# A change to a kernel

A Trainium2 kernel in raw Bass. Each change is traced through the code before it is run; then its result is given, and at the end why.

## The inputs

From the reference program:

~~~python
kernel_name = 'mk_xattn_ffn_d1_seqx_r4_3669d0'
~~~

The reference program's inputs, by name, type and shape:

~~~text
x: float32 [2, 512, 1024]
ctx_4096: float32 [2, 1024, 1024]
L0_xattn_x1_scale: float32 [1]
L0_xattn_x1_zp: float32 [1]
L0_xattn_x2_scale: float32 [1]
L0_xattn_x2_zp: float32 [1]
L0_ffn_W_base: float32 [1024, 1024]
L0_ffn_b_base: float32 [1024]
L0_ffn_W_router: float32 [8, 1024]
L0_ffn_A_stack: float32 [8, 16, 1024]
L0_ffn_B_stack: float32 [8, 1024, 16]
~~~

## The kernel

This version passes the check below. Parts that the changes do not touch are left out, as marked.

~~~python
from contextlib import ExitStack
import concourse.bass as bass
from concourse import mybir
P = 128
ALU = mybir.AluOpType
ACT = mybir.ActivationFunctionType
AX = mybir.AxisListType
F32 = mybir.dt.float32
F32R = mybir.dt.float32r
F16 = mybir.dt.float16
BF16 = mybir.dt.bfloat16
U8 = mybir.dt.uint8
I32 = mybir.dt.int32
U32 = mybir.dt.uint32
OFFSET = 1024.0
OFFSET_PAIR = 0x64006400
MIDDLE = 128.0
EPS = 1e-5
Y_SCALE = 1024.0
W_TOP = 16384.0
FLOOR = 1e-30
EXPONENT = 0x7F800000
RSQRT_SEED = float(0x5F3759DF)
SCALING = 2.0
def xattn_ffn(nc, x, ctx_kv, quant, w_t, bias, ar_t, b_t, out):
    B, S, D = x.shape
    T = B * S // P
    K = D // P
    ER = b_t.shape[0]
    EX = 8
    RANK = ER // EX
    AR = ar_t.shape[1] // K
    H = 512
# ... lines 34 to 39 stand in the diff
    x_tiles = x.rearrange("b (t p) d -> (b t) p d", p=P)
    out_tiles = out.rearrange("b (t p) d -> (b t) p d", p=P)
    ctx_tiles = ctx_kv.rearrange("b (k p) n -> (b k) p n", p=P)
    w_tiles = w_t.rearrange("(k p) n -> k p n", p=P)
    with ExitStack() as stack:
        def sb(name, shape, dt):
            return stack.enter_context(nc.sbuf_tensor(name, shape, dt))
        def sem(name):
            return stack.enter_context(nc.semaphore(name))
        xs = sb("xs", [P, T, D], F32)
        stage = sb("stage", [P, RING, D], F32)
        a2 = sb("a2", [P, N, D], F16)
        a1 = sb("a1", [P, T, D], F16)
        a1_t = sb("a1_t", [P, 4, K, P], F16)
        corr = sb("corr", [P, B, D], F32)
        bias_sb = sb("bias_sb", [P, D], F32)
        b_raw = sb("b_raw", [P, D], F32)
        w_hi = sb("w_hi", [P, K, D], F16)
        w_lo = sb("w_lo", [P, K, D], F16)
        ar_raw = sb("ar_raw", [P, K, AR], F32)
# ... lines 60 to 66 left out
        junk = sb("junk", [P, 2, D], BF16)
        hc = sb("hc", [P, ER], F32)
        hct_hi = sb("hct_hi", [P, P], F32R)
        hct_lo = sb("hct_lo", [P, P], F32R)
        ident = sb("ident", [P, P], F32)
        ident16 = sb("ident16", [P, P], F16)
        ones16 = sb("ones16", [P, 3 * P], F16)
        ones_b = sb("ones_b", [P, P], BF16)
        diag = sb("diag", [P, 3, P], BF16)
        expert_i = sb("expert_i", [P, EX], I32)
        expert = sb("expert", [P, EX], F32)
# ... lines 78 to 82 left out
        mvy = sb("mvy", [P, T, 2], F32)
        mvx = sb("mvx", [P, T, 2], F32)
        bnx = sb("bnx", [P, T, 2, 6], F32)
# ... lines 86 to 95 stand in the diff
        rowsum = sb("rowsum", [P, T], F32)
        row_term = sb("row_term", [P, T], F32)
        y_scale = sb("y_scale", [P, T], F32)
        y_bias = sb("y_bias", [P, T], F32)
# ... lines 100 to 104 left out
        c2 = sb("c2", [P, EX], F32)
        cw = sb("cw", [P, EX], F32)
        ps = stack.enter_context(nc.psum_tensor("ps", [P, 8, H], F32))
# ... lines 108 to 127 stand in the diff
        stage_in = [sem(f"stage_in{r}") for r in range(RING)]
        ar_in, b_in, bias_in = sem("ar_in"), sem("b_in"), sem("bias_in")
        stored = sem("stored")
        ident_ready, iota_ready, ident16_ready, ones_ready = (sem(n) for n in ("ident_ready", "iota_ready",
                                                                              "ident16_ready", "ones_ready"))
        a1_filled, a1_rest_filled, a2_first_filled, a2_filled = sem("a1_filled"), sem("a1_rest_filled"), sem("a2_first_filled"), sem("a2_filled")
        consts_ready = sem("consts_ready")
        vec_step = sem("vec_step")
        x_scaled, x_measured, x_quantised = (sem(n) for n in ("x_scaled", "x_measured", "x_quantised"))
# ... lines 137 to 148 stand in the diff
        y_scaled, y_ready, y_transposed = sem("y_scaled"), sem("y_ready"), sem("y_transposed")
        first_half_hi, first_half_lo = sem("first_half_hi"), sem("first_half_lo")
        yt_hi_ready, yt_lo_ready = sem("yt_hi_ready"), sem("yt_lo_ready")
        ar_done = sem("ar_done")
# ... lines 153 to 195 stand in the diff
            for i, (start, end) in enumerate(LAST_PIECES):
                sp.wait_ge(out_summed, T + i)
                sp.dma_start(out_tiles[T - 1][:, start:end], xs[:, T - 1, start:end]).then_inc(stored, 16)
            sp.wait_ge(stored, 16 * (T - 1 + len(LAST_PIECES)))
        @block.gpsimd
        def _(pool):
# ... lines 202 to 204 left out
            def then(ins):
                steps[0] += 1
                ins.then_inc(pool_step, 1)
                pool.wait_ge(pool_step, steps[0])
# ... lines 209 to 217 left out
            def scale_x(first, last):
                w = slice(first, last)
                pool.wait_ge(x_measured, last)
                inverse = inverse_roots(mvx, w)
                then(nc.gpsimd.tensor_scalar(q_scale[:, w], inverse, inv_s[:, 0:1], None, ALU.mult))
# ... lines 223 to 236 stand in the diff
                                    base=0, pattern=[[-1, P]], channel_multiplier=1).then_inc(ident_ready, 1)
            then(nc.gpsimd.memset(minus_half[:, :], -0.5))
            fill(a2[:, 4:8, :]).then_inc(a2_filled, 1)
            nc.gpsimd.iota(expert_i[:, :], pattern=[[1, EX]], base=0, channel_multiplier=0).then_inc(iota_ready, 1)
            fill(a1[:, 4:8, :]).then_inc(a1_rest_filled, 1)
            fill(a2[:, 8:16, :]).then_inc(a2_filled, 1)
# ... lines 243 to 253 stand in the diff
                if n < 4:
# ... lines 255 to 261 stand in the diff
                act.wait_ge(colsum_done, b + 1)
                nc.scalar.activation(corr[:, b, :].rearrange("p (h n) -> p h n", h=NH),
                                     ps[:, COLSUM_BANK:COLSUM_BANK + NH, :], ACT.Identity,
                                     bias=col_bias, scale=col_scale).then_inc(corr_ready, 1)
            def sum_row(t):
                act.wait_ge(x_quantised, t + 1)
                act.wait_ge(peaks_act, PEAKS)
                if t >= 2:
                    act.wait_ge(rows_summed, t - 1)
                nc.scalar.activation(junk[:, t % 2, :], a1[:, t, :], ACT.Copy, bias=-OFFSET - MIDDLE,
                                     accum_out=rowsum[:, t:t + 1]).then_inc(rows_summed, 1)
            def peaks_ar():
                act.wait_ge(ar_in, 16)
                nc.scalar.activation(junk[:, 0, :].rearrange("p (k c) -> p k c", k=K), ar_raw[:, :, 0:ER], ACT.Abs,
# ... lines 276 to 294 stand in the diff
                act.wait_ge(b_in, 16)
# ... lines 296 to 303 stand in the diff
                act.wait_ge(y_transposed, 1)
                for h, ready in ((0, first_half_hi), (1, yt_hi_ready)):
                    nc.scalar.activation(yt_hi[:, 0, h * K // 2:(h + 1) * K // 2, :].rearrange("p k c -> p (k c)"),
                                         ps[:, YT_BANKS.start + h, :], ACT.Copy).then_inc(ready, 1)
            def split_yt(t):
                act.wait_ge(y_transposed, t + 1)
                nc.scalar.activation(yt_hi[:, t % 2, :, :].rearrange("p (h k) c -> p h (k c)", h=2),
                                     ps[:, YT_BANKS, :], ACT.Copy).then_inc(yt_hi_ready, 1)
            def gate_weight(t):
                act.wait_ge(gate_diff, t + 1)
# ... lines 314 to 362 stand in the diff
        @block.vector
        def _(dve):
            steps = [0]
            def then(ins):
# ... lines 367 to 377 stand in the diff
            def statistics_x(t):
                dve.wait_ge(x0_half if t == 0 else x_in[t], 16)
                nc.vector.bn_stats(bnx[:, t, 0, :], xs[:, t, 0:H])
                dve.wait_ge(x_in[t], 16)
                then(nc.vector.bn_stats(bnx[:, t, 1, :], xs[:, t, H:D]))
                nc.vector.bn_aggr(mvx[:, t, :], bnx[:, t, :, :].rearrange("p a b -> p (a b)")).then_inc(x_measured, 1)
# ... lines 384 to 402 left out
            def quantise_x(t):
                if t == 4:
                    dve.wait_ge(a1_rest_filled, 1)
                dve.wait_ge(x_scaled, t + 1)
                nc.vector.tensor_scalar(low_bytes(a1[:, t, :]), xs[:, t, :], q_scale[:, t:t + 1],
                                        q_bias[:, t:t + 1], ALU.mult, ALU.add).then_inc(x_quantised, 1)
            def take_a1t(t):
                dve.wait_ge(a1_transposed, t + 1)
                if t >= 4:
                    dve.wait_ge(stage1_done, t - 3)
                nc.vector.tensor_scalar(a1_t[:, t % 4, :, :].rearrange("p k c -> p (k c)"),
                                        ps[:, a1_bank(t), :].bitcast(F16), minus_centre, None,
                                        ALU.add).then_inc(a1t_ready, 1)
            def sum_x1(t):
                dve.wait_ge(stage1_done, t + 1)
                dve.wait_ge(x_quantised, t + 1)
                nc.vector.scalar_tensor_tensor(
                    out=xs[:, t, :].rearrange("p (h n) -> p h n", h=NH),
# ... lines 421 to 465 stand in the diff
                                               in1=w_hi[:, k, :], op0=ALU.mult,
                                               op1=ALU.subtract).then_inc(w_lo_ready, 1)
            def split_b():
                dve.wait_ge(b_hi_ready, 1)
                nc.vector.tensor_tensor(b_lo[:, :], b_raw[:, :], b_hi[:, :].bitcast(F32),
                                        ALU.subtract).then_inc(b_lo_ready, 1)
            def split_first_yt():
                for h, hi_ready, lo_ready in ((0, first_half_hi, first_half_lo), (1, yt_hi_ready, yt_lo_ready)):
                    part = (slice(None), 0, slice(h * K // 2, (h + 1) * K // 2))
                    dve.wait_ge(hi_ready, 1)
                    nc.vector.tensor_tensor(yt_lo[part].rearrange("p k c -> p (k c)"), ps[:, YT_BANKS.start + h, :],
                                            yt_hi[part].rearrange("p k c -> p (k c)"),
                                            ALU.subtract).then_inc(lo_ready, 1)
            def split_yt(t):
                def halves(a):
                    return a.rearrange("p (h k) c -> p h (k c)", h=2)
                dve.wait_ge(yt_hi_ready, t + 1)
# ... lines 483 to 489 stand in the diff
                                        ALU.subtract).then_inc(gate_diff, 1)
                then(nc.vector.max_index(top_i[:, :], top[:, :], logits))
# ... lines 492 to 494 left out
                then(nc.vector.reciprocal(gate[:, 3:4], gate[:, 2:3]))
                nc.vector.tensor_scalar(c1[:, :], expert[:, :], top_f[:, 0:1], gate[:, 3:4], ALU.is_equal, ALU.mult)
                then(nc.vector.tensor_scalar(gate[:, 4:5], gate[:, 1:2], gate[:, 3:4], None, ALU.mult))
# ... lines 498 to 519 stand in the diff
                nc.vector.scalar_tensor_tensor(
                    out=xs[:, t, :].rearrange("p (h n) -> p h n", n=H),
                    in0=ps[:, OUT_BANK[t % 2]:OUT_BANK[t % 2] + NH, :], scalar=w_undo,
                    in1=xs[:, t, :].rearrange("p (h n) -> p h n", n=H),
# ... lines 524 to 531 stand in the diff
            nc.vector.reciprocal(inv_s[:, 0:1], prm[:, 0:1])
            nc.vector.reciprocal(inv_s[:, 2:3], prm[:, 2:3]).then_inc(consts_ready, 1)
# ... lines 534 to 540 left out
            nc.vector.tensor_scalar(row_shift, centre_1, MIDDLE, -float(D), ALU.subtract, ALU.mult)
            then(nc.vector.tensor_scalar(row_scale, z2c, s12, -1.0, ALU.mult, ALU.mult))
# ... lines 543 to 550 stand in the diff
            statistics_x(1)
            take_a1t(0)
            statistics_x(2)
# ... lines 554 to 616 stand in the diff
                dve.wait_ge(out_done, T + start // H)
                nc.vector.scalar_tensor_tensor(
                    out=xs[:, last, start:end],
                    in0=ps[:, OUT_BANK[1] + start // H, start % H:start % H + end - start],
                    scalar=w_undo, in1=xs[:, last, start:end],
# ... lines 622 to 631 stand in the diff
                last.then_inc(a1_transposed, 1)
            def column_sums(b, k):
                pe.wait_ge(ctx_ready, b * K + k + 1)
                for h in range(NH):
                    last = nc.tensor.matmul(ps[:, COLSUM_BANK + h, :], ones16[:, 0:P],
                                            a2[:, b * K + k, h * H:(h + 1) * H], start=k == 0, stop=k == K - 1)
                if k == K - 1:
                    last.then_inc(colsum_done, 1)
            def product(t, k):
                n = t // TB * K + k
                pe.wait_ge(ctx_ready, n + 1)
                for h in range(NH):
                    last = nc.tensor.matmul(ps[:, s1_bank(t) + h, :], a1_t[:, t % 4, k, :],
# ... lines 645 to 650 stand in the diff
                for k in range(K):
                    last = nc.tensor.transpose(ps[:, bank + k // 4, (k % 4) * P:(k % 4 + 1) * P],
                                               y[:, k * P:(k + 1) * P], ident[:, :])
# ... lines 654 to 662 stand in the diff
                    nc.tensor.matmul(dst, yt_hi[:, p, k, :], ar_lo[:, k, :], start=False, stop=False)
                    last = nc.tensor.matmul(dst, yt_lo[:, p, k, :], ar_hi[:, k, :], start=False, stop=k == K - 1)
                last.then_inc(ar_done, 1)
            def lora(t, halves=range(NH), stop=False):
                pe.wait_ge(hct_lo_ready, t + 1)
                for part, rhs in ((hct_hi, b_hi), (hct_hi, b_lo), (hct_lo, b_hi)):
                    for h in halves:
                        ins = nc.tensor.matmul(ps[:, OUT_BANK[t % 2] + h, :], part[:, :], rhs[:, h * H:(h + 1) * H],
# ... lines 671 to 748 stand in the diff
            last = T - 1
            pe.wait_ge(yt_lo_ready, T)
            narrow(last)
            pe.wait_ge(out_summed, last - 1)
# ... lines 753 to 758 left out
def kernel(x, ctx_4096, L0_xattn_x1_scale, L0_xattn_x1_zp, L0_xattn_x2_scale, L0_xattn_x2_zp,
# ... lines 760 to 763 left out
    D = x.shape[-1]
    experts, rank, _ = L0_ffn_A_stack.shape
# ... lines 766 to 783 left out
~~~

## The check

Each version is built for the chip and then run in the instruction-level simulator with its race detector on. The run must end, and the outputs must be finite and agree with the reference within bounds. A version can fail by a data race, a semaphore race, a deadlock, NaN or inf, wrong values, a read of memory that it has not written, or a refusal by the build. The simulator fills memory that was never written with NaN and refuses most reads of bytes that still belong to an earlier tile. The race detector takes semaphore waits and drains, with what follows from them, as order. Queue order serves between TensorE's matmuls and transposes, except in the row-tile case below; on another engine it does not order a compute instruction's write after an earlier compute instruction's read, whatever the distance. It also counts as data races, when nothing orders them, two engines on one PSUM bank and 32-partition quadrant, reads included; two matmuls from different row tiles of one tiling mode into one bank and quadrant; and two Pool instructions in which different Q7 cores both read or both write the same 16 partitions, the cores being counted from each operand's start partition. A wait on an engine's compute instruction covers its earlier compute instructions. Most reads of SBUF or PSUM bytes last written under another tensor's name are refused, padding included.

## Change 1, to the kernel above

~~~diff
--- before.py
+++ after.py
@@ -34,6 +34,7 @@
     NH = D // H
     N = B * K
     WARM_UP = 24
+    KEEP_WARM = (2, 5, 3)
     RING = 8
     TB = T // B
     assert ER == P and AR == ER + EX and NH == 2 and K == RING and T == 8 and B == 2
@@ -86,10 +87,11 @@
         rsx = sb("rsx", [P, 5, T], F32)
         minus_half = sb("minus_half", [P, T], F32)
         root = sb("root", [P, 3, T], F32)
-        peak = sb("peak", [P, 2 + K], F32)
+        peak = sb("peak", [P, 2 + K // 2], F32)
         top_w = sb("top_w", [P, 1], F32)
         power = sb("power", [P, 3], F32)
         scale = sb("scale", [P, 3], F32)
+        root_scale = sb("root_scale", [P, 3], F32)
         ar_undo = sb("ar_undo", [P, 1], F32)
         q_scale = sb("q_scale", [P, T], F32)
         q_bias = sb("q_bias", [P, T], F32)
@@ -108,20 +110,21 @@
         (s12, d1, z2c, col_scale, col_bias, row_scale, row_shift, centre_1, minus_centre, den_scale,
          w_undo, ratio) = (con[:, i:i + 1] for i in range(12))
         def s1_bank(t):
-            return 2 * (t % 2)
+            return 2 * (t % 2) if t < TB else 6
         def a1_bank(t):
-            return 4 + t % 2
+            return 4 + t % 2 if t < TB else 3
         def low_bytes(tile):
             return tile.bitcast(U8)[:, 0:2 * D:2]
+        def ar_cols(t, first, last):
+            return slice(2 * P * (t % 2) + first, 2 * P * (t % 2) + last)
         COLSUM_BANK = 6
-        PEAK_BANK = 6
-        PEAK_W_BANK = 4
+        WARM_BANK = 5
+        PEAK_BANK = 4
         YT_BANKS = slice(6, 8)
-        OUT_BANK = [0, 4]
+        OUT_BANK = [4, 0]
         AR_BANK = 2
-        HCT = slice(256, 256 + P)
         LAST_PIECES = ((0, H), (H, H + H // 2), (H + H // 2, D))
-        PEAKS = 2 + K
+        PEAKS = 2 + K // 2
         quant_in = sem("quant_in")
         x0_half = sem("x0_half")
         x_in = [sem(f"x_in{t}") for t in range(T)]
@@ -137,12 +140,11 @@
         a1_transposed, a1t_ready = sem("a1_transposed"), sem("a1t_ready")
         ctx_ready = sem("ctx_ready")
         stage1_done, x1_summed = sem("stage1_done"), sem("x1_summed")
-        colsum_done, corr_ready, x1_ready = sem("colsum_done"), sem("corr_ready"), sem("x1_ready")
+        colsum_done, corr_ready = sem("colsum_done"), sem("corr_ready")
+        x1_ready, x1_pool_ready = sem("x1_ready"), sem("x1_pool_ready")
         rows_summed = sem("rows_summed")
-        ar_diag_ready, ar_peaks_done = sem("ar_diag_ready"), sem("ar_peaks_done")
-        ar_scale_ready, ar_hi_ready, ar_lo_ready = sem("ar_scale_ready"), sem("ar_hi_ready"), sem("ar_lo_ready")
-        peaks_act = sem("peaks_act")
-        w_diag_ready, w_peaks_done, w_scale_ready = sem("w_diag_ready"), sem("w_peaks_done"), sem("w_scale_ready")
+        peaks_act, diag_ready, peaks_done = sem("peaks_act"), sem("diag_ready"), sem("peaks_done")
+        scale_ready, ar_hi_ready, ar_lo_ready = sem("scale_ready"), sem("ar_hi_ready"), sem("ar_lo_ready")
         w_hi_ready, w_lo_ready = sem("w_hi_ready"), sem("w_lo_ready")
         b_hi_ready, b_lo_ready = sem("b_hi_ready"), sem("b_lo_ready")
         y_measured, pool_step = sem("y_measured"), sem("pool_step")
@@ -153,43 +155,45 @@
         gate_diff, gate_exp, hc_ready = sem("gate_diff"), sem("gate_exp"), sem("hc_ready")
         hc_transposed, hct_hi_ready, hct_lo_ready = sem("hc_transposed"), sem("hct_hi_ready"), sem("hct_lo_ready")
         out_done, bias_added, out_summed = sem("out_done"), sem("bias_added"), sem("out_summed")
-        def staged(n):
-            return stage_in[n % RING], 16 * (n // RING + 1)
+        def ctx_staged(n):
+            return stage_in[n % RING], 16 if n < K else 48
+        def w_staged(k):
+            return stage_in[k], 32
         block = stack.enter_context(nc.Block())
         @block.sync
         def _(sp):
             def load_x(t):
                 sp.dma_start(xs[:, t, :], x_tiles[t]).then_inc(x_in[t], 16)
-            def load_staged(n):
-                if n >= RING:
-                    sp.wait_ge(ctx_ready, n - RING + 1)
-                src = ctx_tiles[n] if n < N else w_tiles[n - N]
-                sp.dma_start(stage[:, n % RING, :], src).then_inc(stage_in[n % RING], 16)
+            def load_ctx(n):
+                if n >= K:
+                    sp.wait_ge(w_lo_ready, n - K + 1)
+                sp.dma_start(stage[:, n % RING, :], ctx_tiles[n]).then_inc(stage_in[n % RING], 16)
+            def load_w(k):
+                sp.wait_ge(ctx_ready, k + 1)
+                sp.dma_start(stage[:, k, :], w_tiles[k]).then_inc(stage_in[k], 16)
             sp.dma_start(xs[:, 0, 0:H], x_tiles[0][:, 0:H]).then_inc(x0_half, 16)
             sp.dma_start(xs[:, 0, H:D], x_tiles[0][:, H:D]).then_inc(x_in[0], 16)
             for n in range(3):
-                load_staged(n)
+                load_ctx(n)
             load_x(1)
-            load_staged(3)
-            load_staged(4)
+            load_ctx(3)
+            load_ctx(4)
             load_x(2)
-            load_staged(5)
-            load_staged(6)
+            load_ctx(5)
+            load_ctx(6)
             load_x(3)
-            load_staged(7)
+            load_ctx(7)
+            sp.dma_start(ar_raw[:, :, :].rearrange("p k c -> p (k c)"), ar_t).then_inc(ar_in, 16)
+            for k in range(K):
+                load_w(k)
             load_x(4)
+            sp.dma_start(b_raw[:, :], b_t).then_inc(b_in, 16)
+            sp.dma_start(bias_sb[:, :], bias.partition_broadcast(P)).then_inc(bias_in, 16)
             load_x(5)
-            for n in range(8, 12):
-                load_staged(n)
             load_x(6)
             load_x(7)
-            for n in range(12, N):
-                load_staged(n)
-            sp.dma_start(ar_raw[:, :, :].rearrange("p k c -> p (k c)"), ar_t).then_inc(ar_in, 16)
-            for n in range(N, N + K):
-                load_staged(n)
-            sp.dma_start(b_raw[:, :], b_t).then_inc(b_in, 16)
-            sp.dma_start(bias_sb[:, :], bias.partition_broadcast(P)).then_inc(bias_in, 16)
+            for n in range(K, N):
+                load_ctx(n)
             for t in range(T - 1):
                 sp.wait_ge(out_summed, t + 1)
                 sp.dma_start(out_tiles[t], xs[:, t, :]).then_inc(stored, 16)
@@ -223,14 +227,32 @@
                 then(nc.gpsimd.tensor_tensor(root[:, 2, w], mvx[:, w, 0], q_scale[:, w], ALU.mult))
                 nc.gpsimd.tensor_scalar(q_bias[:, w], root[:, 2, w], -1.0, prm[:, 1:2], ALU.mult,
                                         ALU.add).then_inc(x_scaled, last - first)
-            def scale_y(first, last):
-                w = slice(first, last)
-                pool.wait_ge(y_measured, last)
+            def scale_y(t):
+                w = slice(t, t + 1)
+                pool.wait_ge(y_measured, t + 1)
                 inverse = inverse_roots(mvy, w)
                 then(nc.gpsimd.tensor_scalar(y_scale[:, w], inverse, Y_SCALE, None, ALU.mult))
                 then(nc.gpsimd.tensor_tensor(root[:, 2, w], mvy[:, w, 0], y_scale[:, w], ALU.mult))
-                nc.gpsimd.tensor_scalar(y_bias[:, w], root[:, 2, w], -1.0, None,
-                                        ALU.mult).then_inc(y_scaled, last - first)
+                nc.gpsimd.tensor_scalar(y_bias[:, w], root[:, 2, w], -1.0, None, ALU.mult).then_inc(y_scaled, 1)
+            def make_y(t):
+                pool.wait_ge(y_scaled, t + 1)
+                if t > 0:
+                    pool.wait_ge(y_transposed, t)
+                nc.gpsimd.tensor_scalar(y[:, :], xs[:, t, :], y_scale[:, t:t + 1], y_bias[:, t:t + 1], ALU.mult,
+                                        ALU.add).then_inc(y_ready, 1)
+            def add_corr(t):
+                pool.wait_ge(x1_summed, t + 1)
+                pool.wait_ge(corr_ready, t // TB + 1)
+                nc.gpsimd.tensor_tensor(xs[:, t, :], xs[:, t, :], corr[:, t // TB, :],
+                                        ALU.add).then_inc(x1_pool_ready, 1)
+            def add_bias(t):
+                pool.wait_ge(rows_summed, t + 1)
+                then(nc.gpsimd.tensor_scalar(row_term[:, t:t + 1], rowsum[:, t:t + 1], row_shift, row_scale,
+                                             ALU.add, ALU.mult))
+                pool.wait_ge(y_ready, t + 1)
+                pool.wait_ge(bias_in, 16)
+                then(nc.gpsimd.tensor_scalar(xs[:, t, :], xs[:, t, :], 1.0, row_term[:, t:t + 1], ALU.mult, ALU.add))
+                nc.gpsimd.tensor_tensor(xs[:, t, :], xs[:, t, :], bias_sb[:, :], ALU.add).then_inc(bias_added, 1)
             nc.gpsimd.memset(ident[:, :], 0.0).then_inc(ident_ready, 1)
             pool.wait_ge(ident_ready, 1)
             nc.gpsimd.affine_select(out=ident[:, :], in_=ident[:, :], compare_op=ALU.not_equal, fill=1.0,
@@ -243,11 +265,25 @@
             pool.wait_ge(consts_ready, 1)
             scale_x(1, 2)
             scale_x(2, 4)
-            scale_x(4, 6)
-            scale_x(6, 8)
-            scale_y(0, 2)
+            scale_y(0)
+            make_y(0)
+            scale_y(1)
+            make_y(1)
+            add_corr(2)
+            add_corr(3)
+            scale_y(2)
+            add_bias(0)
+            scale_x(4, 5)
+            scale_y(3)
+            add_bias(1)
             for t in range(2, T):
-                scale_y(t, t + 1)
+                if 3 <= t < T - 1:
+                    scale_y(t + 1)
+                add_bias(t)
+                if t + 3 < T:
+                    scale_x(t + 3, t + 4)
+                if t + 2 < T:
+                    add_corr(t + 2)
         @block.scalar
         def _(act):
             def quantise_ctx(n):
@@ -255,7 +291,7 @@
                     act.wait_ge(a2_first_filled, n // 2 + 1)
                 elif n in (4, 8):
                     act.wait_ge(a2_filled, n // 4)
-                act.wait_ge(*staged(n))
+                act.wait_ge(*ctx_staged(n))
                 nc.scalar.activation(low_bytes(a2[:, n, :]), stage[:, n % RING, :], ACT.Identity,
                                      bias=prm[:, 3:4], scale=inv_s[:, 2:3]).then_inc(ctx_ready, 1)
             def make_corr(b):
@@ -276,19 +312,19 @@
                                      accum_out=peak[:, 0:1]).then_inc(peaks_act, 1)
                 nc.scalar.activation(junk[:, 1, 0:K * EX].rearrange("p (k c) -> p k c", k=K), ar_raw[:, :, ER:AR],
                                      ACT.Abs, accum_out=peak[:, 1:2]).then_inc(peaks_act, 1)
-            def peak_w(k):
-                act.wait_ge(*staged(N + k))
-                act.wait_ge(peaks_act, k + 1)
-                nc.scalar.activation(junk[:, k % 2, :], stage[:, k, :], ACT.Abs,
-                                     accum_out=peak[:, 2 + k:3 + k]).then_inc(peaks_act, 1)
+            def peak_of_two_w(i):
+                act.wait_ge(*w_staged(2 * i))
+                act.wait_ge(*w_staged(2 * i + 1))
+                act.wait_ge(peaks_act, i + 2)
+                nc.scalar.activation(junk[:, :, :], stage[:, 2 * i:2 * i + 2, :], ACT.Abs,
+                                     accum_out=peak[:, 2 + i:3 + i]).then_inc(peaks_act, 1)
             def split_ar():
-                act.wait_ge(ar_scale_ready, 1)
+                act.wait_ge(scale_ready, 1)
                 for cols, i in ((slice(0, ER), 0), (slice(ER, AR), 1)):
                     nc.scalar.activation(ar_hi[:, :, cols], ar_raw[:, :, cols], ACT.Identity,
                                          scale=scale[:, i:i + 1]).then_inc(ar_hi_ready, 1)
             def split_w(k):
-                act.wait_ge(*staged(N + k))
-                act.wait_ge(w_scale_ready, 1)
+                act.wait_ge(scale_ready, 1)
                 nc.scalar.activation(w_hi[:, k, :], stage[:, k, :], ACT.Identity,
                                      scale=scale[:, 2:3]).then_inc(w_hi_ready, 1)
             def split_b():
@@ -296,8 +332,7 @@
                 nc.scalar.activation(b_hi[:, :], b_raw[:, :], ACT.Copy).then_inc(b_hi_ready, 1)
             def make_y(t):
                 act.wait_ge(y_scaled, t + 1)
-                if t > 0:
-                    act.wait_ge(y_transposed, t)
+                act.wait_ge(y_transposed, t)
                 nc.scalar.activation(y[:, :], xs[:, t, :], ACT.Identity, bias=y_bias[:, t:t + 1],
                                      scale=y_scale[:, t:t + 1]).then_inc(y_ready, 1)
             def split_first_yt():
@@ -314,49 +349,43 @@
                 nc.scalar.activation(gate[:, 1:2], gate[:, 0:1], ACT.Exp, scale=ar_undo[:, 0:1]).then_inc(gate_exp, 1)
             def split_hct(t):
                 act.wait_ge(hc_transposed, t + 1)
-                nc.scalar.activation(hct_hi[:, :], ps[:, AR_BANK, HCT], ACT.Copy).then_inc(hct_hi_ready, 1)
+                nc.scalar.activation(hct_hi[:, :], ps[:, AR_BANK, ar_cols(t, 0, P)], ACT.Copy).then_inc(hct_hi_ready, 1)
             act.dma_start(prm[:, :], quant.partition_broadcast(P)).then_inc(quant_in, 16)
             act.wait_ge(ones_ready, 1)
             nc.scalar.activation(gate[:, 0:1], ones16[:, 0:1], ACT.Copy)
             act.wait_ge(quant_in, 16)
             act.wait_ge(consts_ready, 1)
-            for n in range(8):
+            for n in range(K):
                 quantise_ctx(n)
+            peaks_ar()
             act.wait_ge(consts_ready, 2)
             make_corr(0)
-            for n in range(8, N):
+            for i in range(K // 2):
+                peak_of_two_w(i)
+            split_first_yt()
+            for k in range(K):
+                split_w(k)
+            split_yt(1)
+            split_ar()
+            split_b()
+            for n in range(K, K + 6):
                 quantise_ctx(n)
-            peaks_ar()
-            for k in range(4):
-                peak_w(k)
+            gate_weight(0)
+            for n in range(K + 6, N):
+                quantise_ctx(n)
+            split_hct(0)
+            make_y(2)
+            gate_weight(1)
+            sum_row(0)
+            split_yt(2)
+            split_hct(1)
             make_corr(1)
-            peak_w(4)
-            make_y(0)
-            for k in range(5, K):
-                peak_w(k)
-            split_ar()
-            split_first_yt()
-            split_w(0)
-            split_w(1)
-            split_w(2)
-            make_y(1)
-            split_w(3)
-            split_w(4)
-            split_w(5)
-            gate_weight(0)
-            split_w(6)
-            split_w(7)
-            split_b()
-            split_yt(1)
-            split_hct(0)
-            sum_row(0)
             sum_row(1)
-            for t in range(1, T):
+            for t in range(2, T):
+                gate_weight(t)
                 if t + 1 < T:
                     make_y(t + 1)
-                gate_weight(t)
-                if t + 1 < T:
-                    sum_row(t + 1)
+                sum_row(t)
                 split_hct(t)
                 if t + 1 < T:
                     split_yt(t + 1)
@@ -367,11 +396,14 @@
                 steps[0] += 1
                 ins.then_inc(vec_step, 1)
                 dve.wait_ge(vec_step, steps[0])
+            def add_corr(t):
+                dve.wait_ge(x1_summed, t + 1)
+                dve.wait_ge(corr_ready, 1)
+                nc.vector.tensor_tensor(xs[:, t, :], xs[:, t, :], corr[:, 0, :], ALU.add).then_inc(x1_ready, 1)
+                dve.wait_ge(x1_ready, t + 1)
             def statistics_y(t):
-                dve.wait_ge(x1_summed, t + 1)
-                dve.wait_ge(corr_ready, t // TB + 1)
-                nc.vector.tensor_tensor(xs[:, t, :], xs[:, t, :], corr[:, t // TB, :], ALU.add).then_inc(x1_ready, 1)
-                dve.wait_ge(x1_ready, t + 1)
+                if t >= 2:
+                    dve.wait_ge(x1_pool_ready, t - 1)
                 nc.vector.bn_stats(bny[:, t, 0, :], xs[:, t, 0:H])
                 then(nc.vector.bn_stats(bny[:, t, 1, :], xs[:, t, H:D]))
                 nc.vector.bn_aggr(mvy[:, t, :], bny[:, t, :, :].rearrange("p a b -> p (a b)")).then_inc(y_measured, 1)
@@ -421,45 +453,30 @@
                     in0=ps[:, s1_bank(t):s1_bank(t) + 2, :], scalar=s12,
                     in1=xs[:, t, :].rearrange("p (h n) -> p h n", h=NH),
                     op0=ALU.mult, op1=ALU.add).then_inc(x1_summed, 1)
-            def spread(peaks, i):
-                return nc.vector.tensor_scalar(diag[:, i, :], ident16[:, :], peaks, None, ALU.mult)
-            def to_powers(first, last):
-                some = slice(first, last)
-                then(nc.vector.tensor_scalar(power[:, some], power[:, some], FLOOR, None, ALU.max))
-                then(nc.vector.tensor_scalar(power[:, some].bitcast(I32), power[:, some].bitcast(I32), EXPONENT, None,
+            def spread_peaks():
+                dve.wait_ge(peaks_act, PEAKS)
+                then(nc.vector.tensor_reduce(top_w[:, :], peak[:, 2:PEAKS], AX.X, ALU.max))
+                for i, peaks in enumerate((peak[:, 0:1], peak[:, 1:2], top_w[:, :])):
+                    nc.vector.tensor_scalar(diag[:, i, :], ident16[:, :], peaks, None, ALU.mult).then_inc(diag_ready, 1)
+            def make_scales():
+                dve.wait_ge(peaks_done, 1)
+                then(nc.vector.tensor_reduce(power[:, :], ps[:, PEAK_BANK, 0:3 * P].rearrange("p (g n) -> p g n", g=3),
+                                             AX.X, ALU.max))
+                then(nc.vector.tensor_scalar(power[:, :], power[:, :], FLOOR, None, ALU.max))
+                then(nc.vector.tensor_scalar(power[:, :].bitcast(I32), power[:, :].bitcast(I32), EXPONENT, None,
                                              ALU.bitwise_and))
-                then(nc.vector.reciprocal(scale[:, some], power[:, some]))
-            def peaks_ar():
-                dve.wait_ge(peaks_act, 2)
-                spread(peak[:, 0:1], 0)
-                spread(peak[:, 1:2], 1).then_inc(ar_diag_ready, 1)
-            def scale_ar():
-                dve.wait_ge(ar_peaks_done, 1)
-                then(nc.vector.tensor_reduce(power[:, 0:2], ps[:, PEAK_BANK, 0:2 * P].rearrange("p (g n) -> p g n", g=2),
-                                             AX.X, ALU.max))
-                to_powers(0, 2)
+                then(nc.vector.reciprocal(root_scale[:, :], power[:, :]))
+                nc.vector.tensor_scalar(scale[:, :], root_scale[:, :], W_TOP, None, ALU.mult).then_inc(scale_ready, 1)
                 nc.vector.tensor_scalar(ar_undo[:, :], power[:, 1:2], 1.0 / (W_TOP * Y_SCALE), None, ALU.mult)
-                then(nc.vector.tensor_scalar(ratio, scale[:, 0:1], 1.0 / SCALING, None, ALU.mult))
-                nc.vector.tensor_scalar(scale[:, 0:2], scale[:, 0:2], W_TOP, None, ALU.mult).then_inc(ar_scale_ready, 1)
-                dve.wait_ge(ar_scale_ready, 1)
+                then(nc.vector.tensor_scalar(ratio, root_scale[:, 0:1], 1.0 / SCALING, None, ALU.mult))
+                nc.vector.tensor_scalar(w_undo, power[:, 2:3], 1.0 / (W_TOP * Y_SCALE), None, ALU.mult)
+                then(nc.vector.tensor_scalar(den_scale, power[:, 2:3], ratio, None, ALU.mult))
             def split_ar():
                 dve.wait_ge(ar_hi_ready, 2)
                 for cols, i in ((slice(0, ER), 0), (slice(ER, AR), 1)):
                     nc.vector.scalar_tensor_tensor(out=ar_lo[:, :, cols], in0=ar_raw[:, :, cols],
                                                    scalar=scale[:, i:i + 1], in1=ar_hi[:, :, cols],
                                                    op0=ALU.mult, op1=ALU.subtract).then_inc(ar_lo_ready, 1)
-            def peaks_w():
-                dve.wait_ge(peaks_act, PEAKS)
-                then(nc.vector.tensor_reduce(top_w[:, :], peak[:, 2:2 + K], AX.X, ALU.max))
-                spread(top_w[:, :], 2).then_inc(w_diag_ready, 1)
-            def scale_w():
-                dve.wait_ge(w_peaks_done, 1)
-                then(nc.vector.tensor_reduce(power[:, 2:3], ps[:, PEAK_W_BANK, 0:P], AX.X, ALU.max))
-                to_powers(2, 3)
-                nc.vector.tensor_scalar(w_undo, power[:, 2:3], 1.0 / (W_TOP * Y_SCALE), None, ALU.mult)
-                nc.vector.tensor_scalar(den_scale, power[:, 2:3], ratio, None, ALU.mult)
-                nc.vector.tensor_scalar(scale[:, 2:3], scale[:, 2:3], W_TOP, None, ALU.mult).then_inc(w_scale_ready, 1)
-                dve.wait_ge(w_scale_ready, 1)
             def split_w(k):
                 dve.wait_ge(w_hi_ready, k + 1)
                 nc.vector.scalar_tensor_tensor(out=w_lo[:, k, :], in0=stage[:, k, :], scalar=scale[:, 2:3],
@@ -483,7 +500,7 @@
                 nc.vector.tensor_tensor(halves(yt_lo[:, t % 2, :, :]), ps[:, YT_BANKS, :],
                                         halves(yt_hi[:, t % 2, :, :]), ALU.subtract).then_inc(yt_lo_ready, 1)
             def gate_tile(t):
-                logits = ps[:, AR_BANK, ER:AR]
+                logits = ps[:, AR_BANK, ar_cols(t, ER, AR)]
                 dve.wait_ge(ar_done, t + 1)
                 then(nc.vector.max(top[:, :], logits))
                 nc.vector.tensor_scalar(gate[:, 0:1], top[:, 1:2], top[:, 0:1], None,
@@ -498,22 +515,16 @@
                 then(nc.vector.tensor_scalar(c2[:, :], expert[:, :], top_f[:, 1:2], gate[:, 4:5],
                                              ALU.is_equal, ALU.mult))
                 then(nc.vector.tensor_tensor(cw[:, :], c1[:, :], c2[:, :], ALU.add))
+                if t > 0:
+                    dve.wait_ge(hc_transposed, t)
                 nc.vector.tensor_tensor(hc[:, :].rearrange("p (e r) -> p e r", e=EX),
-                                        ps[:, AR_BANK, 0:ER].rearrange("p (e r) -> p e r", e=EX),
+                                        ps[:, AR_BANK, ar_cols(t, 0, ER)].rearrange("p (e r) -> p e r", e=EX),
                                         cw[:, :].unsqueeze(2).to_broadcast([P, EX, RANK]),
                                         ALU.mult).then_inc(hc_ready, 1)
             def split_hct(t):
                 dve.wait_ge(hct_hi_ready, t + 1)
-                nc.vector.tensor_tensor(hct_lo[:, :], ps[:, AR_BANK, HCT], hct_hi[:, :].bitcast(F32),
+                nc.vector.tensor_tensor(hct_lo[:, :], ps[:, AR_BANK, ar_cols(t, 0, P)], hct_hi[:, :].bitcast(F32),
                                         ALU.subtract).then_inc(hct_lo_ready, 1)
-            def add_bias(t):
-                dve.wait_ge(rows_summed, t + 1)
-                then(nc.vector.tensor_scalar(row_term[:, t:t + 1], rowsum[:, t:t + 1], row_shift, row_scale,
-                                             ALU.add, ALU.mult))
-                dve.wait_ge(y_ready, t + 1)
-                dve.wait_ge(bias_in, 16)
-                nc.vector.scalar_tensor_tensor(out=xs[:, t, :], in0=xs[:, t, :], scalar=row_term[:, t:t + 1],
-                                               in1=bias_sb[:, :], op0=ALU.add, op1=ALU.add).then_inc(bias_added, 1)
             def sum_out(t):
                 dve.wait_ge(out_done, t + 1)
                 dve.wait_ge(bias_added, t + 1)
@@ -524,8 +535,11 @@
                     op0=ALU.mult, op1=ALU.add).then_inc(out_summed, 1)
             nc.vector.memset(ones16[:, :], 1.0).then_inc(ones_ready, 1)
             nc.vector.memset(ones_b[:, :], 1.0).then_inc(ones_ready, 1)
-            for tile, first, filled in ((a2, 0, a2_first_filled), (a1, 0, a1_filled), (a2, 2, a2_first_filled),
-                                        (a1, 2, a1_filled)):
+            nc.vector.memset(a2[:, 0:2, :].rearrange("p t d -> p (t d)").bitcast(U32),
+                             OFFSET_PAIR).then_inc(a2_first_filled, 1)
+            dve.wait_ge(ident_ready, 2)
+            nc.vector.tensor_copy(ident16[:, :], ident[:, :]).then_inc(ident16_ready, 1)
+            for tile, first, filled in ((a1, 0, a1_filled), (a2, 2, a2_first_filled), (a1, 2, a1_filled)):
                 nc.vector.memset(tile[:, first:first + 2, :].rearrange("p t d -> p (t d)").bitcast(U32),
                                  OFFSET_PAIR).then_inc(filled, 1)
             dve.wait_ge(quant_in, 16)
@@ -543,8 +557,6 @@
             then(nc.vector.tensor_scalar(col_scale, d1, s12, None, ALU.mult))
             nc.vector.tensor_scalar(col_bias, col_scale, z2c, -float(D), ALU.mult, ALU.mult).then_inc(consts_ready, 1)
             dve.wait_ge(a1_filled, 2)
-            dve.wait_ge(ident_ready, 2)
-            nc.vector.tensor_copy(ident16[:, :], ident[:, :]).then_inc(ident16_ready, 1)
             statistics_x(0)
             scale_first_x()
             quantise_x(0)
@@ -554,63 +566,56 @@
             quantise_x(1)
             statistics_x(3)
             take_a1t(1)
+            dve.wait_ge(iota_ready, 1)
+            nc.vector.tensor_copy(expert[:, :], expert_i[:, :])
             sum_x1(0)
             quantise_x(2)
             take_a1t(2)
+            add_corr(0)
+            statistics_y(0)
             quantise_x(3)
-            statistics_x(4)
-            statistics_x(5)
             sum_x1(1)
             take_a1t(3)
+            sum_x1(2)
+            spread_peaks()
+            make_scales()
+            split_first_yt()
+            add_corr(1)
+            statistics_y(1)
+            sum_x1(3)
+            for k in range(4):
+                split_w(k)
+            split_yt(1)
+            split_ar()
+            for k in range(4, K):
+                split_w(k)
+            statistics_y(2)
+            gate_tile(0)
+            split_b()
+            statistics_x(4)
+            split_hct(0)
+            statistics_y(3)
+            gate_tile(1)
             quantise_x(4)
-            quantise_x(5)
-            sum_x1(2)
-            take_a1t(4)
-            statistics_x(6)
-            statistics_x(7)
-            sum_x1(3)
-            statistics_y(0)
-            statistics_y(1)
-            quantise_x(6)
-            quantise_x(7)
-            take_a1t(5)
-            peaks_ar()
-            sum_x1(4)
-            take_a1t(6)
-            scale_ar()
-            sum_x1(5)
-            peaks_w()
-            scale_w()
-            take_a1t(7)
-            sum_x1(6)
-            split_first_yt()
-            split_w(0)
-            split_w(1)
-            sum_x1(7)
-            split_w(2)
-            split_ar()
-            split_w(3)
-            split_w(4)
-            dve.wait_ge(iota_ready, 1)
-            then(nc.vector.tensor_copy(expert[:, :], expert_i[:, :]))
-            gate_tile(0)
-            split_w(5)
-            statistics_y(2)
-            split_w(6)
-            split_w(7)
-            split_b()
-            split_yt(1)
-            split_hct(0)
-            add_bias(0)
-            for t in range(1, T):
+            split_yt(2)
+            split_hct(1)
+            sum_out(0)
+            for t in range(2, T):
                 gate_tile(t)
+                if t + 2 < T:
+                    take_a1t(t + 2)
                 sum_out(t - 1)
+                if t + 3 < T:
+                    statistics_x(t + 3)
+                if t + 2 < T:
+                    sum_x1(t + 2)
                 split_hct(t)
-                add_bias(t)
+                if t + 3 < T:
+                    quantise_x(t + 3)
+                if t + 1 < T:
+                    split_yt(t + 1)
                 if t + 2 < T:
                     statistics_y(t + 2)
-                if t + 1 < T:
-                    split_yt(t + 1)
             last = T - 1
             dve.wait_ge(bias_added, T)
             for start, end in LAST_PIECES:
@@ -622,10 +627,15 @@
                     op0=ALU.mult, op1=ALU.add).then_inc(out_summed, 1)
         @block.tensor
         def _(pe):
+            def keep_warm(n):
+                for _ in range(n):
+                    nc.tensor.matmul(ps[:, WARM_BANK, 0:3 * P], ones16[:, 0:P], ones16[:, :], start=True, stop=True)
             def transpose_a1(t):
                 pe.wait_ge(x_quantised, t + 1)
-                if t >= 2:
-                    pe.wait_ge(a1t_ready, t - 1)
+                if t == TB:
+                    pe.wait_ge(x1_summed, TB)
+                elif t >= 2:
+                    pe.wait_ge(a1t_ready, t - 1 if t < TB else t)
                 bank = ps[:, a1_bank(t), :].bitcast(F16)
                 for k in range(K):
                     last = nc.tensor.transpose(bank[:, k * P:(k + 1) * P], a1[:, t, k * P:(k + 1) * P], ident16[:, :])
@@ -645,6 +655,11 @@
                                             a2[:, n, h * H:(h + 1) * H], start=k == 0, stop=k == K - 1)
                 if k == K - 1:
                     last.then_inc(stage1_done, 1)
+            def late_product(t):
+                pe.wait_ge(a1t_ready, t + 1)
+                pe.wait_ge(corr_ready, 2)
+                for k in range(K):
+                    product(t, k)
             def transpose_y(t):
                 pe.wait_ge(y_ready, t + 1)
                 bank = YT_BANKS.start
@@ -654,9 +669,9 @@
                 last.then_inc(y_transposed, 1)
             def transpose_hc(t):
                 pe.wait_ge(hc_ready, t + 1)
-                nc.tensor.transpose(ps[:, AR_BANK, HCT], hc[:, :], ident[:, :]).then_inc(hc_transposed, 1)
+                nc.tensor.transpose(ps[:, AR_BANK, ar_cols(t, 0, P)], hc[:, :], ident[:, :]).then_inc(hc_transposed, 1)
             def narrow(t):
-                dst = ps[:, AR_BANK, 0:AR]
+                dst = ps[:, AR_BANK, ar_cols(t, 0, AR)]
                 p = t % 2
                 for k in range(K):
                     nc.tensor.matmul(dst, yt_hi[:, p, k, :], ar_hi[:, k, :], start=k == 0, stop=False)
@@ -671,78 +686,91 @@
                                                start=False, stop=stop and part is hct_lo)
                 if stop:
                     ins.then_inc(out_done, 1)
-            def wide(t, k, stop, halves=range(NH)):
+            def wide(t, k, stop, halves=range(NH), parts=(0, 1, 2)):
                 p = t % 2
                 hi, lo = yt_hi[:, p, k, :], yt_lo[:, p, k, :]
-                for part, rhs in ((hi, w_hi), (hi, w_lo), (lo, w_hi)):
+                every = ((hi, w_hi), (hi, w_lo), (lo, w_hi))
+                for i in parts:
+                    part, rhs = every[i]
                     for h in halves:
                         ins = nc.tensor.matmul(ps[:, OUT_BANK[p] + h, :], part, rhs[:, k, h * H:(h + 1) * H],
-                                               start=k == 0 and part is hi and rhs is w_hi, stop=stop and part is lo)
+                                               start=k == 0 and i == 0, stop=stop and i == 2)
                 if stop:
                     ins.then_inc(out_done, 1)
             pe.wait_ge(ones_ready, 2)
             for _ in range(WARM_UP):
                 nc.tensor.matmul(ps[:, COLSUM_BANK, 0:3 * P], ones16[:, 0:P], ones16[:, :], start=True, stop=True)
             column_sums(0, 0)
+            keep_warm(KEEP_WARM[0])
             column_sums(0, 1)
+            keep_warm(KEEP_WARM[1])
             pe.wait_ge(ident16_ready, 1)
             transpose_a1(0)
             column_sums(0, 2)
-            for t in range(T):
+            keep_warm(KEEP_WARM[2])
+            for t in range(TB):
                 pe.wait_ge(a1t_ready, t + 1)
                 if t >= 2:
                     pe.wait_ge(x1_summed, t - 1)
                 for k in range(K):
-                    if t == T - 2 and k == 6:
-                        pe.wait_ge(w_diag_ready, 1)
-                        nc.tensor.matmul(ps[:, PEAK_W_BANK, 0:P], ones_b[:, :], diag[:, 2, :],
-                                         start=True, stop=True).then_inc(w_peaks_done, 1)
+                    if t == TB - 1 and k == 3:
+                        pe.wait_ge(diag_ready, 3)
+                        nc.tensor.matmul(ps[:, PEAK_BANK, 0:3 * P], ones_b[:, :],
+                                         diag[:, :, :].rearrange("p g n -> p (g n)"),
+                                         start=True, stop=True).then_inc(peaks_done, 1)
                     product(t, k)
                     if t == 0 and k >= 3:
                         column_sums(0, k)
-                    if t == TB:
-                        if k == 0:
-                            pe.wait_ge(corr_ready, 1)
-                        column_sums(1, k)
-                    if t == TB + 1 and k == 6:
-                        pe.wait_ge(corr_ready, 2)
-                        pe.wait_ge(ar_diag_ready, 1)
-                        nc.tensor.matmul(ps[:, PEAK_BANK, 0:2 * P], ones_b[:, :],
-                                         diag[:, 0:2, :].rearrange("p g n -> p (g n)"),
-                                         start=True, stop=True).then_inc(ar_peaks_done, 1)
-                    if t == T - 2 and k == 2:
-                        pe.wait_ge(ar_scale_ready, 1)
+                    if t + 1 < TB and k == 4:
+                        transpose_a1(t + 1)
+                    if t == TB - 1 and k == 4:
                         transpose_y(0)
-                    if t + 1 < T and k == (6 if t == 0 else 4):
-                        transpose_a1(t + 1)
-            pe.wait_ge(x1_summed, T - 1)
-            pe.wait_ge(first_half_lo, 1)
             for k in range(K):
+                pe.wait_ge(w_hi_ready, k + 1)
+                if k == 0:
+                    pe.wait_ge(first_half_lo, 1)
                 if k == K // 2:
                     pe.wait_ge(yt_lo_ready, 1)
+                wide(0, k, False, parts=(0, 2))
+            transpose_y(1)
+            pe.wait_ge(x1_summed, TB)
+            pe.wait_ge(yt_lo_ready, 2)
+            for k in range(K):
+                wide(1, k, False, parts=(0, 2))
+            pe.wait_ge(ar_lo_ready, 2)
+            narrow(0)
+            for k in range(K):
                 pe.wait_ge(w_lo_ready, k + 1)
-                wide(0, k, False)
-                if k == 3:
-                    pe.wait_ge(x1_summed, T)
-                    pe.wait_ge(yt_lo_ready, 1)
-                    pe.wait_ge(ar_lo_ready, 2)
-                    narrow(0)
+                wide(0, k, False, parts=(1,))
+            narrow(1)
+            transpose_hc(0)
+            for k in range(K):
+                wide(1, k, False, parts=(1,))
                 if k == 4:
-                    transpose_y(1)
+                    pe.wait_ge(b_lo_ready, 1)
+                    lora(0, stop=True)
                 if k == 6:
-                    transpose_hc(0)
-            pe.wait_ge(b_lo_ready, 1)
-            lora(0, stop=True)
-            for t in range(1, T - 1):
+                    transpose_y(2)
+            transpose_hc(1)
+            pe.wait_ge(yt_lo_ready, 3)
+            for k in range(K):
+                column_sums(1, k)
+            lora(1, stop=True)
+            for t in range(2, T - 1):
                 pe.wait_ge(yt_lo_ready, t + 1)
                 narrow(t)
-                if t >= 2:
-                    pe.wait_ge(out_summed, t - 1)
+                pe.wait_ge(out_summed, t - 1)
                 for k in range(K):
                     wide(t, k, k == K - 1)
-                    if k == 2:
+                    if k == 0 and t + 2 < T:
+                        transpose_a1(t + 2)
+                    if k == 2 and t + 2 < T:
+                        late_product(t + 2)
+                    if k == 3:
                         transpose_hc(t)
-                    if k == 3:
+                    if k == 4:
+                        if t + 2 < T:
+                            pe.wait_ge(x1_summed, t + 3)
                         transpose_y(t + 1)
                     if k == 5:
                         lora(t)
~~~

### Trace

1. Hunks in order.
- `KEEP_WARM`; `peak` shrinks to 6 columns; new `root_scale`.
- Banks: `s1_bank` 0,2,0,2 then 6; `a1_bank` 4,5,4,5 then 3; `WARM_BANK` 5; `PEAK_BANK` 4; `OUT_BANK` [4,0]; `ar_cols` splits bank 2 at column 256; `PEAKS` 6.
- Semaphores merged (`diag_ready`, `peaks_done`, `scale_ready`), `x1_pool_ready` added.
- SP: `stage` carries ctx 0-7, W, ctx 8-15 (counts 16/32/48).
- Pool gains `make_y`, `add_corr`, `add_bias`, new order.
- ScalarE: `peak_of_two_w`, `ar_cols`, new order.
- VectorE: `add_corr`, `spread_peaks`, `make_scales`, a `hc_transposed` wait, earlier `ident16`, new order.
- TensorE: `keep_warm`, `late_product`, `wide(parts)`, new order.

2. Stage ring. `load_w(k)` waits `ctx_ready >= k+1`; `load_ctx(n>=8)` waits `w_lo_ready >= n-7`, which follows `w_hi_ready`, `scale_ready` and so the peak reads. Each increment of `stage_in[r]` follows a wait on the previous count, and the removed W wait in `split_w` is covered by `peak_of_two_w`. Closed.

3. Bank 5: is `transpose_a1(1)` after `keep_warm`? Both are TensorE, queue order. `transpose_a1(3)` waits `a1t_ready >= 2`. Bank 4: the peak matmul at t=3 follows `a1t_ready >= 4`. `wide(0)` into banks 4,5 waits `w_hi_ready`, behind `scale_ready`, behind the `make_scales` read. No overlap there.

4. Banks 6,7, first half. `transpose_y(0)` waits `y_ready >= 1`, from Pool `make_y(0)`, behind `y_measured`, behind VectorE `add_corr(0)` with `corr_ready >= 1`. `transpose_y(1)` follows `yt_lo_ready >= 1` in the `wide(0)` loop. `transpose_y(2)` follows `yt_lo_ready >= 2`; `column_sums(1)` follows `yt_lo_ready >= 3`. Each overwrite has its wait.

5. Banks 6,7, loop. `late_product(4)` waits `corr_ready >= 2`; loop t waits `yt_lo_ready >= t+1` first. `transpose_y(t+1)` waits `x1_summed >= t+3`: t=2 gives 5, `sum_x1(4)`; t=5 gives 8; at t=6 nothing new was written. Ordered.

6. Bank 3. `transpose_a1(4)` waits `x1_summed >= 4` (banks 2,3 of tile 3); t=5..7 wait `a1t_ready >= t`, the take of tile t-1. `wide(1)` into banks 0,1 and `narrow(0)` into bank 2 follow `x1_summed >= TB`. Held.

7. Bank 2 with two column halves: does `narrow(1)` collide with VectorE's use of tile 0? The TensorE lines are `narrow(0)`, the loop `pe.wait_ge(w_lo_ready, k + 1)` with `wide(0, ..., parts=(1,))`, then `narrow(1)` with no wait of its own, then `transpose_hc(0)` whose `hc_ready >= 1` wait comes only afterwards. `narrow(0)` writes bank 2, columns 0:136, and raises `ar_done` to 1. `narrow(1)` writes bank 2, columns 256:392, all 128 partitions.

8. What TensorE has seen from VectorE before `narrow(1)`: the latest is `w_lo_ready >= 8`, from `split_w(7)`. The VectorE order is `split_w(4..7)`, `statistics_y(2)`, `gate_tile(0)`. So `gate_tile(0)` lies after everything TensorE waited for.

9. What `gate_tile(0)` waits on: `ar_done >= 1`, raised by `narrow(0)`. It reads `ps[:, AR_BANK, 128:136]` in `max` and `max_index`, and columns 0:128 in the `hc` product. Before it, `statistics_y(2)` waits `x1_pool_ready >= 1`, Pool `add_corr(2)`, which rests on `x1_summed >= 3` and `make_y(1)` (`y_transposed >= 1`); `split_yt(1)` rests on `y_transposed >= 2`. All of these TensorE points precede `narrow(1)`. The `max` is printed directly after the `ar_done` wait, so the lines left out of `gate_tile` cannot order it.

10. Neither direction has a wait: the `max` read and the 24 matmuls of `narrow(1)` touch bank 2 on the same quadrants. The Trainium skill, "PSUM — Partial Sum Buffer", states that a different address in the same bank and quadrant still collides, and the check counts two engines on one bank and quadrant as a data race. In the loop the same pair is closed: `narrow(t)` waits `yt_lo_ready >= t+1`, and `split_yt(t)` stands after `split_hct(t-1)` for t>=3. For t=2, `split_yt(2)` precedes `split_hct(1)`, but `lora(1)` waits `hct_lo_ready >= 2` before `narrow(2)`. Only `narrow(1)` against `gate_tile(0)` stays open, a race on every schedule.

11. A second bank 2 pair: `transpose_hc(0)` follows `narrow(1)`; `gate_tile(1)` waits `ar_done >= 2` and follows VectorE `split_hct(0)`, which waits `hct_hi_ready >= 1`. `transpose_hc(1)` waits `hc_ready >= 2`. That pair closes.

12. Could a deadlock come earlier? VectorE `spread_peaks` needs `peaks_act >= 6`: ScalarE runs `make_corr(0)` (column sums end in t=0), then four W peaks needing `load_w`, needing `ctx_ready` 1..8. TensorE t=3, k=3 waits `diag_ready >= 3` after `take_a1t(3)` and `sum_x1(2)`. `transpose_y(0)` needs Pool `make_y(0)`, after `scale_x(2, 4)` and `statistics_y(0)`. VectorE `quantise_x(2)` needs `statistics_x(3)`, earlier. `transpose_y(1)` needs `statistics_y(1)`, after `split_first_yt`. Progress reaches `narrow(1)`.

13. Later cycles. `gate_weight(0)` follows `quantise_ctx(13)`, needing `w_lo_ready >= 6`, given before `gate_tile(0)`. `make_y(2)` needs `scale_y(2)`, after `add_corr(3)`. VectorE `quantise_x(4)` needs `scale_x(4, 5)` after `add_bias(0)`, needing `sum_row(0)` after `gate_weight(1)`, needing `gate_tile(1)`, which stands before `quantise_x(4)`. Pool t=2 runs `add_bias(2)`, `scale_x(5, 6)`, `add_corr(4)`; `statistics_y(4)` waits `x1_pool_ready >= 3`, the third increment. No cycle appears.

14. Earlier races? `junk`: `peak_of_two_w(0)` waits `peaks_act >= 2`, covering both `peaks_ar` writes; i=3 waits 5; `sum_row` waits 6. `y`: Pool `make_y(1)` waits `y_transposed >= 1`, ScalarE `make_y(2)` waits 2. `make_scales`: `scale` is written from `root_scale` after a `then`; `ratio` is fenced before `den_scale`. `expert` loses its `then`, but later `then` waits cover it. `add_corr(0)` on `xs[:, 0]` waits `x1_summed >= 1`.

15. Pool operands are SBUF only, all starting at partition 0, so each core keeps its own partitions; `add_bias` fences its two in-place steps with `then`. The peak matmul is 384 fp32 columns, within one bank. SBUF growth is a few bytes.

16. Weighing. The build should accept the kernel, and no deadlock or unwritten read stands before the finding. The unordered pair of step 10, `narrow(1)` writing bank 2 while `gate_tile(0)` reads it, does not depend on timing, so the race detector is expected to report a PSUM bank conflict there first.

Verdict before the run: it fails with a data race (chance of passing: 6 in 100).

### Result

The version failed with a data race.

~~~text
PsumBankConflict: PSUM bank conflict (core 0): DVE READ(ps) and the earlier PE WRITE(ps) both use PSUM bank 2, partitions 0-31, and nothing orders them: the earlier instruction is PE instruction #270 and engine DVE is only synchronized with PE instructions through #251.
Prior Instruction I-1509 :  PE Matmult out=[dt.float32@ps_set+1280:[[4096, 128], [1, 136]]] in=[dt.float16@ar_hi_set:[[1088, 128], [1, 136]], dt.float16@yt_lo_set+1024:[[2048, 128], [1, 128]]] start_tensor_calc=False stop_tensor_calc=False tile_size=(128, 128) tile_position=(0, 0) 
Current Instruction I-846 : DVE Max wait:S[ar_done]>=1 out=[dt.float32@top_set:[[8, 128], [1, 8]]] in=[dt.float32@ps_set+1152:[[4096, 128], [1, 8]]]  update:S[vec_step]++1
~~~

## Trying a fix

Step 10 found it. PE #270, output offset 1280, is a `narrow(1)` matmul at bank 2, columns 256:392; DVE `Max`, offset 1152, is `gate_tile(0)` at column 128. DVE is synchronized only through #251. TensorE needs `hc_ready >= 1`, after tile 0's last bank 2 read, before `narrow(1)`.

~~~diff
--- before.py
+++ after.py
@@ -743,4 +743,5 @@
                 pe.wait_ge(w_lo_ready, k + 1)
                 wide(0, k, False, parts=(1,))
+            pe.wait_ge(hc_ready, 1)
             narrow(1)
             transpose_hc(0)
~~~

`hc_ready` reaches 1 with the last bank 2 read of `gate_tile(0)`, so `narrow(1)` now follows them all. `transpose_hc(0)` stays behind it, so the `split_hct(0)` reads follow both. No cycle is added: `transpose_hc(0)` already held this wait, and `gate_tile(0)` needs only `ar_done >= 1` and `gate_weight(0)`, neither of which needs `narrow(1)`. The remaining risk is a second fault in the reordered loop that this one hid. Chance of passing: 85 in 100.

The patched version passed the check.

The run confirms that ordering `narrow(1)` behind `gate_tile(0)` clears the check; the patched version was not run on a chip. The fault is cured, giving up the overlap of those two. One phrase is wrong: the cause calls `hc_ready >= 1` "after tile 0's last bank 2 read". Both `split_hct(0)` reads come later, after `transpose_hc(0)`; the forecast names the reads of `gate_tile(0)` correctly.

## Why change 1 failed

The rule comes from the Trainium skill, "PSUM — Partial Sum Buffer": two engines on one bank and quadrant collide even at disjoint columns, so `ar_cols` keeps the values of tiles 0 and 1 apart but orders nothing. In the original kernel `narrow(1)` stood behind `lora(0, stop=True)` and `yt_lo_ready >= 2`, both reached after `gate_tile(0)`. On a chip an overlap would raise `PSUM_COLLISION` and could corrupt the logits read.

The trace in hindsight. Steps 7 to 10 decided it: they named the pair of accesses and applied the bank rule. One phrase is false: step 15, "SBUF growth is a few bytes". `peak` drops from 10 to 6 fp32 columns (16 bytes) and `root_scale` adds 12, a net shrink of 4 bytes per partition. Step 15's "SBUF only, all starting at partition 0" rested partly on left-out lines such as `inverse_roots`. The trace named no second fault; the patched version adds one wait and changes nothing else, and its pass supports steps 2 to 6 and 11 to 14 in the simulator.

To carry over. When a reorder moves a matmul group earlier and gives it other columns of a PSUM bank that VectorE or ScalarE still reads or writes, look for a wait between the two by bank and quadrant, since disjoint columns do not separate them. Check the hand-written first tiles apart from the loop, where the usual wait may not yet stand.
